# A change to a kernel

A Trainium2 kernel in Tile. Each change is traced through the code before it is run; then its result is given, and at the end why.

## The inputs

From the reference program:

~~~python
kernel_name = 'mk_gnn_resnorm_d1_gnn_r8_4a25e2'
_drawn_inputs = setup_inputs
def setup_inputs(seed: int=0):
    np.random.seed(seed)
    _w = jnp.asarray
    def _rec_inputs():
        import jax
        import jax.numpy as jnp
        _gk = jax.random.key(seed)
        x = -0.0005121 + 1.001 * jax.random.normal(jax.random.fold_in(_gk, 1), (12500, 64), jnp.float32)
        src = jax.random.randint(jax.random.fold_in(_gk, 2), (400000,), 0, 12500, jnp.int32)
        dst = jnp.minimum((12500 * jax.random.uniform(jax.random.fold_in(_gk, 3), (400000,)) ** 2.0).astype(jnp.int32), 99999)
        _o = jnp.argsort(dst, stable=True)
        src = src[_o]
        dst = dst[_o]
        edge_attr_64 = -8.16379e-05 + 0.999858 * jax.random.normal(jax.random.fold_in(_gk, 12), (400000, 64), jnp.float32)
        return (x, src, dst, edge_attr_64)
    x, src, dst, edge_attr_64 = _rec_inputs()
    def _L0_gnn_setup():
        import jax, jax.numpy as jnp
        import numpy as np
        N_NODES = 6250
        N_EDGES = 200000
        HID = 64
        key = jax.random.key(seed)
        ks = jax.random.split(key, 8)
        node_feat = jax.random.normal(ks[0], (N_NODES, HID), dtype=jnp.float32)
        edge_feat = jax.random.normal(ks[1], (N_EDGES, HID), dtype=jnp.float32)
        src = jax.random.randint(ks[2], (N_EDGES,), 0, N_NODES, dtype=jnp.int32)
        dst = jax.random.randint(ks[3], (N_EDGES,), 0, N_NODES, dtype=jnp.int32)
        s1 = 1.0 / np.sqrt(HID)
        s2 = 1.0 / np.sqrt(2 * HID)
        W1 = jax.random.uniform(ks[4], (HID, 2 * HID), jnp.float32, -s1, s1)
        b1 = jax.random.uniform(ks[5], (2 * HID,), jnp.float32, -s1, s1)
        W2 = jax.random.uniform(ks[6], (2 * HID, HID), jnp.float32, -s2, s2)
        b2 = jax.random.uniform(ks[7], (HID,), jnp.float32, -s2, s2)
        return {'node_feat': node_feat, 'edge_feat': edge_feat, 'src': src, 'dst': dst, 'W1': W1, 'b1': b1, 'W2': W2, 'b2': b2}
    _L0_gnn_all = _L0_gnn_setup()
    _L0_gnn_in = {k: v for k, v in _L0_gnn_all.items() if k in ('W1', 'b1', 'W2', 'b2')}
    del _L0_gnn_all
    return {'x': x, 'src': src, 'dst': dst, 'edge_attr_64': edge_attr_64, 'L0_gnn_W1': _L0_gnn_in['W1'], 'L0_gnn_b1': _L0_gnn_in['b1'], 'L0_gnn_W2': _L0_gnn_in['W2'], 'L0_gnn_b2': _L0_gnn_in['b2']}
def setup_inputs(seed=0):
    import zlib
    import numpy as np
    out = dict(_drawn_inputs(seed))
    spreads = {}
    factors = {'L0_gnn_b1': 3.143}
    for name, (base, spread) in spreads.items():
        noise = np.random.default_rng([zlib.crc32(name.encode()), seed]).standard_normal(out[name].shape)
        drawn = base * np.exp(spread * noise) if base else spread * noise
        out[name] = jnp.asarray(drawn.astype(out[name].dtype))
    for name, factor in factors.items():
        out[name] = (out[name] * factor).astype(out[name].dtype)
    return out
~~~

## The kernel

This version passes the check below.

~~~python
from contextlib import ExitStack
import concourse.bass as bass
import concourse.tile as tile
from concourse import mybir
from concourse.masks import make_identity
from concourse._compat import with_exitstack
F32 = mybir.dt.float32
I32 = mybir.dt.int32
AF = mybir.ActivationFunctionType
OP = mybir.AluOpType
AX = mybir.AxisListType
PSUM = bass.MemoryType.PSUM
DRAM = bass.MemoryType.DRAM
N, E, H = 12500, 400000, 64
P = 128
G = 125
K = E // (G * P)
EG = K * P
EPS = 1e-5
@with_exitstack
def gnn(ctx, tc, x, src, dst, ea, w1, b1, w2, b2, out):
    nc = tc.nc
    cp = ctx.enter_context(tc.tile_pool(name="const", bufs=1))
    dp = ctx.enter_context(tc.tile_pool(name="dram", bufs=1, space=DRAM))
    ep = ctx.enter_context(tc.tile_pool(name="edge", bufs=3))
    wk = ctx.enter_context(tc.tile_pool(name="work", bufs=3))
    ohp = ctx.enter_context(tc.tile_pool(name="oh", bufs=4))
    ps = ctx.enter_context(tc.tile_pool(name="ps", bufs=2, space=PSUM))
    ctx.enter_context(tc.manual_schedule())
    agg = dp.tile([N + 256, H], F32, name="agg")
    ident = cp.tile([P, P], F32, name="ident")
    make_identity(nc, ident)
    io256 = cp.tile([P, 256], F32, name="io256")
    nc.gpsimd.iota(io256, pattern=[[1, 256]], base=0, channel_multiplier=0, allow_small_or_imprecise_dtypes=True)
    iop = cp.tile([P, 2], F32, name="iop")
    nc.gpsimd.iota(iop, pattern=[[128, 2]], base=0, channel_multiplier=1, allow_small_or_imprecise_dtypes=True)
    src_i = cp.tile([P, G, K], I32, name="src_i")
    dst_i = cp.tile([P, G, K], I32, name="dst_i")
    nc.sync.dma_start(src_i, src.rearrange("(g p k) -> p g k", p=P, k=K))
    nc.scalar.dma_start(dst_i, dst.rearrange("(g p k) -> p g k", p=P, k=K))
    base_i = cp.tile([1, G], I32, name="base_i")
    nc.vector.tensor_copy(base_i, dst_i[0:1, :, 0])
    nc.vector.memset(base_i[:, 0:1], 0)
    base_f1 = cp.tile([1, G], F32, name="base_f1")
    nc.vector.tensor_copy(base_f1, base_i)
    base_f = cp.tile([P, G], F32, name="base_f")
    nc.gpsimd.partition_broadcast(base_f, base_f1)
    rel = cp.tile([P, G, K], F32, name="rel")
    nc.vector.tensor_tensor(rel, dst_i, base_f[:, :, None].to_broadcast([P, G, K]), OP.subtract)
    delta = cp.tile([P, G], F32, name="delta")
    nc.vector.memset(delta[:, 0:1], -1.0)
    nc.vector.tensor_tensor(delta[:, 1:], base_f[:, 1:], base_f[:, :-1], OP.subtract)
    coh = cp.tile([P, 2, G], F32, name="coh")
    for w in range(2):
        nc.vector.tensor_scalar(coh[:, w, :], delta, iop[:, w:w + 1], None, op0=OP.is_equal)
    prev = None
    eav = ea.rearrange("(g p k) f -> g p (k f)", p=P, k=K)
    for g in range(G):
        et = ep.tile([P, K, H], F32, name="et")
        nc.sync.dma_start(et.rearrange("p k f -> p (k f)"), eav[g])
        gt = ep.tile([P, K, H], F32, name="gt")
        for k in range(K):
            nc.gpsimd.indirect_dma_start(
                out=gt[:, k, :], out_offset=None, in_=x,
                in_offset=bass.IndirectOffsetOnAxis(ap=src_i[:, g, k:k + 1], axis=0))
        nc.vector.tensor_add(et, et, gt)
        pw = [ps.tile([P, H], F32, name=f"pw{w}") for w in range(2)]
        for k in range(K):
            oh = ohp.tile([P, 256], F32, name="oh")
            nc.vector.tensor_scalar(oh, io256, rel[:, g, k:k + 1], None, op0=OP.is_equal)
            for w in range(2):
                nc.tensor.matmul(pw[w], oh[:, w * P:(w + 1) * P], et[:, k, :], start=(k == 0), stop=(k == K - 1))
            if k == K - 2 and prev is not None:
                for w in range(2):
                    nc.tensor.matmul(pw[0][0:1, :], coh[:, w, g:g + 1], prev[:, w, :], start=False, stop=False, skip_group_check=True)
        win = wk.tile([P, 2, H], F32, name="win")
        for w in range(2):
            nc.scalar.copy(win[:, w, :], pw[w])
        prev = win
        b = nc.scalar.value_load(base_i[0:1, g:g + 1], min_val=0, max_val=N - 1)
        nc.scalar.dma_start(agg[bass.ds(b, 256), :].rearrange("(w p) f -> p w f", p=P), win)
    w1s = cp.tile([H, P], F32, name="w1s")
    nc.sync.dma_start(w1s, w1)
    w2s = cp.tile([P, H], F32, name="w2s")
    nc.sync.dma_start(w2s, w2)
    b1s = cp.tile([P, 1], F32, name="b1s")
    nc.sync.dma_start(b1s, b1[:, None])
    b2s = cp.tile([P, H], F32, name="b2s")
    nc.sync.dma_start(b2s, bass.AP(tensor=b2.tensor, offset=b2.offset, ap=[[0, P], [1, H]]))
    eps = cp.tile([P, 1], F32, name="eps")
    nc.vector.memset(eps, EPS)
    for r0 in range(0, N, 512):
        blocks = [(r, min(P, N - r)) for r in range(r0, min(r0 + 512, N), P)]
        nb = len(blocks)
        m = blocks[-1][1]
        at = wk.tile([P, 4, H], F32, name="at")
        xt = wk.tile([P, 4, H], F32, name="xt")
        for t, s, q in ((at, agg, nc.sync), (xt, x, nc.scalar)):
            if m == P:
                q.dma_start(t, s[r0:r0 + 512, :].rearrange("(b p) f -> p b f", p=P))
            else:
                for i, (r, n) in enumerate(blocks):
                    q.dma_start(t[:n, i, :], s[r:r + n, :])
        pt = ps.tile([H, 4, P], F32, name="pt", bufs=1)
        for i, (r, n) in enumerate(blocks):
            nc.tensor.transpose(pt[:, i, :n], at[:n, i, :], ident[:n, :n])
        aT = wk.tile([H, 4, P], F32, name="aT")
        if m < P:
            nc.vector.memset(aT, 0.0)
        for i, (r, n) in enumerate(blocks):
            nc.vector.tensor_copy(aT[:, i, :n], pt[:, i, :n])
        ph = ps.tile([P, 4, P], F32, name="ph", bufs=1)
        nc.tensor.matmul(ph[:, :nb, :], w1s, aT[:, :nb, :], start=True, stop=True)
        hT = wk.tile([P, 4, P], F32, name="hT")
        nc.scalar.activation(hT[:, :nb, :], ph[:, :nb, :], AF.Relu, bias=b1s)
        py = ps.tile([P, 4, H], F32, name="py", bufs=1)
        for i, (r, n) in enumerate(blocks):
            nc.tensor.matmul(py[:n, i, :], hT[:, i, :n], w2s, start=True, stop=True)
            y = wk.tile([P, H], F32, name="y")
            nc.vector.tensor_add(y[:n], py[:n, i, :], b2s[:n])
            nc.vector.tensor_add(y[:n], y[:n], xt[:n, i, :])
            st = wk.tile([P, 6], F32, name="st")
            nc.vector.bn_stats(st[:n], y[:n])
            mv = wk.tile([P, 2], F32, name="mv")
            nc.vector.bn_aggr(mv[:n], st[:n])
            sd = wk.tile([P, 1], F32, name="sd")
            nc.scalar.activation(sd[:n], mv[:n, 1:2], AF.Sqrt, bias=eps[:n])
            nc.vector.reciprocal(sd[:n], sd[:n])
            nc.vector.tensor_scalar(y[:n], y[:n], mv[:n, 0:1], sd[:n], op0=OP.subtract, op1=OP.mult)
            nc.sync.dma_start(out[r:r + n, :], y[:n])
_INS = ["x", "src", "dst", "edge_attr_64", "L0_gnn_W1", "L0_gnn_b1", "L0_gnn_W2", "L0_gnn_b2"]
def kernel(**inputs):
    import numpy as _np
    import concourse.bacc as _bacc
    from concourse.bass_utils import run_bass_kernel_spmd as _run
    nc = _bacc.Bacc("TRN2", target_bir_lowering=False, num_devices=1)
    arrays, args = {}, []
    for name in _INS:
        a = _np.ascontiguousarray(inputs[name])
        arrays[f"in_{name}_dram"] = a
        args.append(nc.dram_tensor(f"in_{name}_dram", a.shape, mybir.dt.from_np(a.dtype), kind="ExternalInput").ap())
    o = nc.dram_tensor("out_0_dram", (N, H), F32, kind="ExternalOutput").ap()
    with tile.TileContext(nc) as tc:
        gnn(tc, *args, o)
    r = _run(nc, [arrays], core_ids=[0])
    return r.results[0]["out_0_dram"]
~~~

## The check

Each version is built for the chip and then run in the instruction-level simulator with its race detector on. The run must end, and the outputs must be finite and agree with the reference within bounds. A version can fail by a data race, a semaphore race, a deadlock, NaN or inf, wrong values, a read of memory that it has not written, or a refusal by the build. The simulator fills memory that was never written with NaN and refuses most reads of bytes that still belong to an earlier tile. Tile gives a tile its slot at its first write; tiles of one tag take their slots in the order in which the code first writes them, while other ready work may be reordered; a deadlock over slots is found when the kernel is built.

## Change 1, to the kernel above

~~~diff
--- before.py
+++ after.py
@@ -17,6 +17,49 @@
 K = E // (G * P)
 EG = K * P
 EPS = 1e-5
+NA = 12800
+def any_order(tc, ctx, x, src, dst, ea, agg, ident, iop):
+    nc = tc.nc
+    with tc.tile_pool(name="gen", bufs=1) as gp, tc.tile_pool(name="gps", bufs=1, space=PSUM) as gps:
+        z = gp.tile([P, NA // P * H], F32, name="z")
+        nc.vector.memset(z, 0.0)
+        nc.sync.dma_start(agg.rearrange("(p a) f -> p (a f)", p=P), z)
+        low = gp.tile([P, P], F32, name="low")
+        nc.gpsimd.iota(low, pattern=[[-1, P]], base=0, channel_multiplier=1, allow_small_or_imprecise_dtypes=True)
+        nc.vector.tensor_scalar(low, low, 0.0, None, op0=OP.is_gt)
+        spare = gp.tile([P, 1], F32, name="spare")
+        nc.vector.tensor_scalar(spare, iop[:, 0:1], float(N), None, op0=OP.add)
+        with tc.For_i(0, E, P) as e0:
+            si = gp.tile([P, 1], I32, name="si")
+            di = gp.tile([P, 1], I32, name="di")
+            et = gp.tile([P, H], F32, name="get")
+            xt = gp.tile([P, H], F32, name="gxt")
+            nc.sync.dma_start(si, src[bass.ds(e0, P)][:, None])
+            nc.sync.dma_start(di, dst[bass.ds(e0, P)][:, None])
+            nc.sync.dma_start(et, ea[bass.ds(e0, P), :])
+            nc.gpsimd.indirect_dma_start(out=xt, out_offset=None, in_=x, in_offset=bass.IndirectOffsetOnAxis(ap=si, axis=0))
+            nc.vector.tensor_add(et, et, xt)
+            df = gp.tile([P, 1], F32, name="df")
+            nc.vector.tensor_copy(df, di)
+            pp = gps.tile([P, P + H], F32, name="gpp")
+            pr, pm = pp[:, :P], pp[:, P:]
+            nc.tensor.transpose(pr, df.to_broadcast([P, P]), ident)
+            same = gp.tile([P, P], F32, name="same")
+            nc.vector.tensor_scalar(same, pr, df, None, op0=OP.is_equal)
+            nc.tensor.matmul(pm, same, et, start=True, stop=True)
+            bef = gp.tile([P, P], F32, name="bef")
+            nc.vector.tensor_mul(bef, same, low)
+            row = gp.tile([P, 3], F32, name="row")
+            nc.vector.tensor_reduce(row[:, 0:1], bef, AX.X, OP.max)
+            nc.vector.tensor_sub(row[:, 1:2], spare, df)
+            nc.vector.tensor_mul(row[:, 1:2], row[:, 1:2], row[:, 0:1])
+            nc.vector.tensor_add(row[:, 2:3], row[:, 1:2], df)
+            ix = gp.tile([P, 1], I32, name="ix")
+            nc.vector.tensor_copy(ix, row[:, 2:3])
+            old = gp.tile([P, H], F32, name="old")
+            nc.gpsimd.indirect_dma_start(out=old, out_offset=None, in_=agg, in_offset=bass.IndirectOffsetOnAxis(ap=ix, axis=0))
+            nc.vector.tensor_add(old, old, pm)
+            nc.gpsimd.indirect_dma_start(out=agg, out_offset=bass.IndirectOffsetOnAxis(ap=ix, axis=0), in_=old, in_offset=None)
 @with_exitstack
 def gnn(ctx, tc, x, src, dst, ea, w1, b1, w2, b2, out):
     nc = tc.nc
@@ -27,7 +70,7 @@
     ohp = ctx.enter_context(tc.tile_pool(name="oh", bufs=4))
     ps = ctx.enter_context(tc.tile_pool(name="ps", bufs=2, space=PSUM))
     ctx.enter_context(tc.manual_schedule())
-    agg = dp.tile([N + 256, H], F32, name="agg")
+    agg = dp.tile([NA, H], F32, name="agg")
     ident = cp.tile([P, P], F32, name="ident")
     make_identity(nc, ident)
     io256 = cp.tile([P, 256], F32, name="io256")
@@ -53,6 +96,26 @@
     coh = cp.tile([P, 2, G], F32, name="coh")
     for w in range(2):
         nc.vector.tensor_scalar(coh[:, w, :], delta, iop[:, w:w + 1], None, op0=OP.is_equal)
+    dg = cp.tile([G, EG + 1], I32, name="dg")
+    nc.gpsimd.dma_start(dg[:, :EG], dst.rearrange("(g e) -> g e", g=G))
+    nc.vector.memset(dg[:, EG:], N)
+    nc.sync.dma_start(dg[:G - 1, EG:], dst.rearrange("(g e) -> g e", g=G)[1:, 0:1])
+    b0 = cp.tile([G, 1], F32, name="b0")
+    nc.vector.tensor_copy(b0, dg[:, 0:1])
+    nc.vector.memset(b0[0:1], 0.0)
+    vio = cp.tile([G, 4], F32, name="vio")
+    cmp = cp.tile([G, EG], F32, name="cmp")
+    nc.vector.tensor_tensor(cmp, dg[:, :EG], dg[:, 1:], OP.is_gt)
+    nc.vector.tensor_reduce(vio[:, 0:1], cmp, AX.X, OP.max)
+    nc.vector.tensor_scalar(vio[:, 1:2], dg[:, EG - 1:EG], b0, 255.0, op0=OP.subtract, op1=OP.is_gt)
+    nc.vector.tensor_scalar(vio[:, 2:3], dg[:, EG:], b0, 256.0, op0=OP.subtract, op1=OP.is_gt)
+    nc.vector.tensor_reduce(vio[:, 3:4], vio[:, 0:3], AX.X, OP.max)
+    pv = ps.tile([1, G], F32, name="pt", bufs=1)
+    nc.tensor.transpose(pv, vio[:, 3:4], ident[:G, :G])
+    bad_f = cp.tile([1, 1], F32, name="bad_f")
+    nc.vector.tensor_reduce(bad_f, pv, AX.X, OP.max)
+    bad_i = cp.tile([1, 1], I32, name="bad_i")
+    nc.vector.tensor_copy(bad_i, bad_f)
     prev = None
     eav = ea.rearrange("(g p k) f -> g p (k f)", p=P, k=K)
     for g in range(G):
@@ -79,6 +142,9 @@
         prev = win
         b = nc.scalar.value_load(base_i[0:1, g:g + 1], min_val=0, max_val=N - 1)
         nc.scalar.dma_start(agg[bass.ds(b, 256), :].rearrange("(w p) f -> p w f", p=P), win)
+    bad = nc.values_load(bad_i, min_val=0, max_val=1)
+    with tc.If(bad == 1):
+        any_order(tc, ctx, x, src, dst, ea, agg, ident, iop)
     w1s = cp.tile([H, P], F32, name="w1s")
     nc.sync.dma_start(w1s, w1)
     w2s = cp.tile([P, H], F32, name="w2s")
~~~

### Trace

**Step 1. Inventory.**
- Hunk 1 adds `NA = 12800` and `any_order`. It opens SBUF pool "gen" (`bufs=1`) and PSUM pool "gps" (one tag, `gpp`), zeroes `agg`, and loops `tc.For_i(0, E, P)` over gathers, a matmul and a scatter.
- Hunk 2 grows `agg` from 12756 to 12800 rows.
- Hunk 3 adds const tiles `dg`, `b0`, `vio`, `cmp`, `bad_f`, `bad_i`, and a PSUM tile `pv` under the name "pt", `bufs=1`.
- Hunk 4 adds `nc.values_load(bad_i, ...)` and `tc.If(bad == 1)` between the window loop and the node phase.

**Step 2. Shapes.** K = 400000 / (125·128) = 25 and EG = 3200. `dg` is [125, 3201] int32, 12804 bytes per partition; `cmp` is 12800 bytes. `agg.rearrange("(p a) f -> p (a f)", p=P)` gives 12800/128 = 100 rows of 64, so 6400 columns, equal to `NA // P * H`. The window write `agg[bass.ds(b, 256), :]` has b at most 12499 and ends at 12755, inside 12800.

**Step 3. Space.** Does SBUF hold it? Const was about 42 KB plus small weights, and gains about 25.6 KB. Edge holds 3·(6400+6400) = 38400 bytes, oh 4096, work about 25 KB. Gen is `z` at 25600 plus a few KB. The sum is about 165 KB, far under the roughly 208 KiB usable that the Trainium skill's SBUF page gives.
PSUM is tighter: pw0 and pw1 with two buffers take 4 banks; pt, ph and py take 3; `gpp` ([128,192] fp32, 768 bytes) takes 1. That makes exactly 8 of 8.

**Step 4. Who writes `dg`?** `nc.gpsimd.dma_start(dg[:, :EG], ...)` fills columns 0..3199, int32 to int32, no cast. `nc.vector.memset(dg[:, EG:], N)` writes column 3200 on 125 rows; the sync DMA then overwrites rows 0..123 with the first dst of groups 1..124. Could the two reorder? Both write the same bytes of one tile, so Tile records the write-after-write and makes the DMA wait. Row 124 keeps 12500. The DMA's source `[1:, 0:1]` is 124 single elements, inefficient but in bounds: the last is index 124·3200. All bytes are written before `cmp` reads them.

**Step 5. Flag arithmetic.** `cmp` compares dst[e] > dst[e+1] within a group and against the next group's first element. The integers are below 2^24, so the fp32 ALU is exact. Inputs are sorted by `argsort(dst, stable=True)`, so column 0 of `vio` is 0.
Trip g = 0: `b0[0]` is set to 0; dst covers u up to about 0.008, so values reach about 0 or 1. The differences are tiny.
Trip g = 62: u from about 0.496 to 0.504, a span near 12500·0.008 = 100.
Trip g = 124: u from 0.992, first dst near 12301; last minus base about 198, and 12500 − 12301 = 199. Sampling noise in such a span is a few units. Limits of 255 and 256 hold, so columns 1 and 2 are 0.
All three columns are written before the reduction over `vio[:, 0:3]`; column 3 is written by that reduction, and it is what the transpose reads.

**Step 6. `pv` and the "pt" slot.** Transposing `vio[:, 3:4]` ([125,1]) with `ident[:G, :G]` gives [1,125] in PSUM, fp32 to fp32. `tensor_reduce(bad_f, pv, ...)` has one PSUM input, legal for VectorE. Does the shared single slot block? `pv` is first written before the loop; its last reader is that reduction, which waits for nothing later. The node phase's `pt` is first written much later, after `pv` can be released. No cycle forms. The smaller shape is harmless, since a tag's slots take the largest tile.

**Step 7. The flag load.** `bad_i` is 0 on these inputs, inside `min_val=0, max_val=1`. Its writer is a VectorE copy; the register loads on other engines depend on it as readers of a tile, so Tile places their waits. The branch on 0 skips the body on every engine.

**Step 8. Does skipping break the later reads of `agg`?** The node phase reads `agg` after the If. The preceding writers on the executed path are the scalar-queue window DMAs. If the reader's only wait were on the skipped body, the reads would be unordered. Tile schedules an If as one discrete unit and generates its semaphores; the printed code bypasses none of that, with no `tile_critical` or hand-made wait around the branch. The builder's own handling is not printed, so this remains the residual risk rather than a finding.

**Step 9. Building the body.** Although skipped, it must build. `df.to_broadcast([P, P])` is an fp32 operand with step 0 in the free dimension; partitions still come from dim 0. The transpose writes `pr`, VectorE reads it into `same`, then the matmul writes `pm` in the same bank: it consumes `same`, so it follows the read, and its `start=True` clears bits, not `pr`'s data. `old + pm` has one PSUM input. No GpSimd compute operand is in PSUM; the indirect DMAs go through gpsimd as needed.
Indices: `src[bass.ds(e0, P)]` with e0 up to 399872 ends at 400000. `spare` is 12500 + p, at most 12627, below 12800.

**Step 10. Would the body be right if taken?** For lane p, `low[p,j]` is 1 where p > j; `bef` max is 1 when an earlier lane has the same dst, and `ix` becomes 12500 + p. Destination rows are therefore unique within one scatter, heeding the warning of the Trainium skill's DMA page that a repeated row keeps one writer's data. The first lane of each dst receives the full `same`-weighted sum. The next trip's gather of `agg` follows the scatter by the loop's full barrier.

**Step 11. Numerics on the executed path.** The window loop is unchanged apart from the height of `agg`. `coh`, `rel` and `prev` are untouched; rows below 12500 are covered because each window starts no more than 256 after the previous one. Rows past the last window stay unwritten, but the node phase stops at row N.

**Step 12. Weighing.** No step leaves a certain fault. The riskiest new access is the node phase's read of `agg` across an untaken `with tc.If(bad == 1):`; it closes on that line being a Tile construct whose ordering Tile produces. The next risk is a builder rule on the loop nested in the branch, or on the exactly full PSUM. The forecast is a pass, with values equal to the earlier version's.

Verdict before the run: it passes the check (chance of passing: 77 in 100).

### Result

The version passed the check.

## Why change 1 passed

A near version was refused by the build:

~~~text
ValueError: Not enough space for pool "gps" with 4 kb per partition, max_allocated=0 in MemoryType.PSUM. There was 1 banks left
  Pool allocated at kernel.py:23
  line 210, in kernel: gnn(tc, *args, o)
~~~

From that version to this one:

~~~diff
--- before.py
+++ after.py
@@ -42,9 +42,9 @@
             df = gp.tile([P, 1], F32, name="df")
             nc.vector.tensor_copy(df, di)
-            pr = gps.tile([P, P], F32, name="gpr")
+            pp = gps.tile([P, P + H], F32, name="gpp")
+            pr, pm = pp[:, :P], pp[:, P:]
             nc.tensor.transpose(pr, df.to_broadcast([P, P]), ident)
             same = gp.tile([P, P], F32, name="same")
             nc.vector.tensor_scalar(same, pr, df, None, op0=OP.is_equal)
-            pm = gps.tile([P, H], F32, name="gpm")
             nc.tensor.matmul(pm, same, et, start=True, stop=True)
             bef = gp.tile([P, P], F32, name="bef")
~~~

The narrowest place is PSUM. Pool `ps` has `bufs=2`, so `pw0` and `pw1` take four banks. `pt`, `ph` and `py`, each with `bufs=1`, take three more, and `pv` reuses the name "pt" and so adds none. One bank of eight is left when `any_order` opens `gps`.

The line that keeps it right is `pp = gps.tile([P, P + H], F32, name="gpp")`: 192 floats, 768 bytes, one 2 KiB bank, with `pr` and `pm` as slices. The near version gave `pr` and `pm` tiles of their own, "gpr" and "gpm". Each was padded to a bank, hence "4 kb per partition" against "There was 1 banks left".

Sharing the bank is sound in the printed code. `same` is computed from `pr`, the matmul into `pm` takes `same` as operand, and its `start=True` clears written-bits, not data, as the Trainium skill's PSUM page states.

The branch body is built even when not taken. On the sorted inputs, by the trace's arithmetic, `bad` is 0, so the body's values were likely not run; the pass says little about them. The deciding rule, that PSUM tiles are padded to a bank and all pools open together must fit in eight, comes from the message and the code.

On a chip. No chip run of this version is shown, and a pass in the simulator leaves that open.

The trace in hindsight. The forecast was right. Step 3 decided it: 4 + 3 + 1 makes "exactly 8 of 8", and step 6 shows `pv` sharing the "pt" slot. Step 3 is false in a side number: "work about 25 KB" is 3·7008 = 21024 bytes with small tiles padded to 32, so its "about 165 KB" is nearer 160 KB; the room is ample either way. The pass settles step 8's doubt about the read of `agg` after a skipped branch and step 12's about building the nested loop and the full PSUM; both had rested on the builder. Step 10, on the body's values, is likely not run.

To carry over. When a change opens a further PSUM pool inside a kernel, even in a branch not taken, count banks per tag times `bufs` over all open pools, each small tile as a whole bank. Where two small finished results share a tile, check that they lie in disjoint slices or that the second write follows the read of the first.
